# A change to a kernel

A Trainium2 kernel in raw Bass. Each change is traced through the code before it is run; then its result is given, and at the end why.

## The inputs

From the reference program:

~~~python
kernel_name = 'mk_recurrent_d1_jaxref_r4_177763'
_drawn_inputs = setup_inputs
def setup_inputs(seed: int=0):
    np.random.seed(seed)
    _w = jnp.asarray
    def _L0_attn_setup():
        import jax, jax.numpy as jnp
        import numpy as np
        D_INNER = 512
        D_STATE = 16
        DT_RANK = 128
        BATCH = 2
        SEQLEN = 512
        key = jax.random.key(seed)
        ks = jax.random.split(key, 5)
        x = jax.random.normal(ks[0], (BATCH, SEQLEN, D_INNER), dtype=jnp.float32)
        x_proj_w = jax.random.normal(ks[1], (DT_RANK + 2 * D_STATE, D_INNER), dtype=jnp.float32) * (1.0 / np.sqrt(D_INNER))
        dt_proj_w = jax.random.normal(ks[2], (D_INNER, DT_RANK), dtype=jnp.float32) * (1.0 / np.sqrt(DT_RANK))
        dt_proj_b = jax.random.normal(ks[3], (D_INNER,), dtype=jnp.float32) * 0.1
        a_init = jnp.broadcast_to(jnp.arange(1, D_STATE + 1, dtype=jnp.float32)[None, :], (D_INNER, D_STATE))
        A_log = jnp.log(a_init)
        D_param = jnp.ones((D_INNER,), dtype=jnp.float32)
        return {'x': x, 'x_proj_w': x_proj_w, 'dt_proj_w': dt_proj_w, 'dt_proj_b': dt_proj_b, 'A_log': A_log, 'D_param': D_param}
    _L0_attn_in = _L0_attn_setup()
    def _L0_ffn_setup():
        import jax, jax.numpy as jnp
        import numpy as np
        N, S, D = (8, 512, 512)
        O = 512
        E = 8
        K = 2
        key = jax.random.key(seed)
        ks = jax.random.split(key, 5)
        scale_in = 1.0 / np.sqrt(D)
        x = jax.random.normal(ks[0], (N, S, D), dtype=jnp.float32)
        gate_w = jax.random.uniform(ks[1], (D, E), dtype=jnp.float32, minval=-scale_in, maxval=scale_in)
        gate_b = jax.random.uniform(ks[2], (E,), dtype=jnp.float32, minval=-scale_in, maxval=scale_in)
        expert_w = jax.random.uniform(ks[3], (E, D, O), dtype=jnp.float32, minval=-scale_in, maxval=scale_in)
        expert_b = jax.random.uniform(ks[4], (E, O), dtype=jnp.float32, minval=-scale_in, maxval=scale_in)
        return {'x': x, 'gate_w': gate_w, 'gate_b': gate_b, 'expert_w': expert_w, 'expert_b': expert_b}
    _L0_ffn_in = _L0_ffn_setup()
    _d = {'L0_attn_x': _L0_attn_in['x'], 'L0_attn_x_proj_w': _L0_attn_in['x_proj_w'], 'L0_attn_dt_proj_w': _L0_attn_in['dt_proj_w'], 'L0_attn_dt_proj_b': _L0_attn_in['dt_proj_b'], 'L0_attn_A_log': _L0_attn_in['A_log'], 'L0_attn_D_param': _L0_attn_in['D_param'], 'L0_ffn_gate_w': _L0_ffn_in['gate_w'], 'L0_ffn_gate_b': _L0_ffn_in['gate_b'], 'L0_ffn_expert_w': _L0_ffn_in['expert_w'], 'L0_ffn_expert_b': _L0_ffn_in['expert_b']}
    _x0 = _d['L0_attn_x']
    _d['L0_attn_x'] = jax.random.normal(jax.random.fold_in(jax.random.key(seed), 1), (16, 512, 512), dtype=_x0.dtype)
    del _x0
    return _d
def setup_inputs(seed=0):
    import zlib
    import numpy as np
    out = dict(_drawn_inputs(seed))
    spreads = {'L0_attn_D_param': (1.0, 0.2)}
    factors = {}
    for name, (base, spread) in spreads.items():
        noise = np.random.default_rng([zlib.crc32(name.encode()), seed]).standard_normal(out[name].shape)
        drawn = base * np.exp(spread * noise) if base else spread * noise
        out[name] = jnp.asarray(drawn.astype(out[name].dtype))
    for name, factor in factors.items():
        out[name] = (out[name] * factor).astype(out[name].dtype)
    return out
~~~

## The kernel

This version passes the check below. Parts that the changes do not touch are left out, as marked.

~~~python
from contextlib import ExitStack
import concourse.bass as bass
from concourse import mybir
ALU = mybir.AluOpType
ACT = mybir.ActivationFunctionType
AXIS = mybir.AxisListType
F32 = mybir.dt.float32
F32R = mybir.dt.float32r
U32 = mybir.dt.uint32
P = 128
LN_EPS = 1e-5
DA_BANKS = 3
AGAIN = 59
D_SLOTS = 4
DBX_PAIRS = 4
QUAD = 4
STEPS = {0: "Z1", 9: "Z2", 16: "NT0", 18: "NT1", 20: "NT2", 23: "NT3", 25: "NX0", 27: "NX1", 30: "Z3",
         37: "NK", 41: "NR", 43: "NS", 46: "NZ0"}
FIRST_STEPS = {0: "Z1", 9: "Z2", 21: "NT0", 23: "NT1", 25: "NT2", 27: "NT3", 29: "NX0", 31: "NX1", 33: "Z3",
               40: "NK", 45: "NR", 46: "NS", 50: "NZ0"}
LEAD_STEPS = ["NT0", "NT1", "NT2", "NT3", "NX0", "NX1", "NR", "NS", "NZ0", "NK"]
ORDER = list(STEPS.values())
COPY_AT = {6: "Z1", 15: "Z2", 22: "NT0", 24: "NT1", 25: "NT2", 28: "NT3", 31: "NX0", 34: "NX1", 37: "Z3",
           46: "NR", 48: "NS", 51: "NZ0"}
FIRST_COPY_AT = {6: "Z1", 15: "Z2", 27: "NT0", 29: "NT1", 31: "NT2", 33: "NT3", 35: "NX0", 37: "NX1", 39: "Z3",
                 51: "NR", 52: "NS", 56: "NZ0"}
DELTA_AT = {10: "Z1", 19: "Z2", 41: "Z3", 55: "NZ0"}
FIRST_DELTA_AT = {10: "Z1", 19: "Z2", 43: "Z3", 60: "NZ0"}
FRONT = {"sum": (2, 3, 4, 4), "mean": 5, "square": (5, 7, 10, 11), "root": 12, "step": (13, 14, 15),
         "apply": (16, 17, 18, 18), "gate": 34, "rank": 40}
FIRST_FRONT = {"sum": (9, 10, 11, 12), "mean": 13, "square": (13, 14, 15, 16), "root": 16, "step": (17, 18, 19),
               "apply": (19, 19, 20, 20), "gate": 37, "rank": 44}
XD_AT = {62: 0, 14: 1, 32: 2, 47: 3}
XD_ADD_AT = 1
POOL_C = (2, 2, 1, 0)
TILES = 15
TILE_AT = {j: i for i, j in enumerate((8, 11, 15, 18, 22, 26, 29, 33, 36, 40, 44, 47, 51, 54, 58))}
FIRST_TILE_AT = {14 + (i * 34) // 10: i for i in range(TILES)}
LAST_TILE_AT = {5 + (i * 34) // 10: i for i in range(TILES)}
TURN_LEAD = 4
EVAC_LAG = 1
RELU_LAG = 6
BUSY_UNITS = range(16, 35)
LOAD_LAG = EVAC_LAG
STORE_LAG = 1
ROWS_AT = (61, 63)
SEND_AT = (11, 11)
COPY_Y_AT = {26: 0, 41: 1, 57: 2, 8: 3}
SIG_AT = ((28, 29, 30), (43, 44, 45), (58, 59, 60), (9, 11, 12))
LAST_SIG_AT = ((27, 28, 29), (43, 44, 45), (47, 48, 49), (51, 53, 54))
FIRST_AT = {3: (0, 1), 4: (2,), 6: (3,)}
SECOND_AT = {5: (0,), 6: (1,), 8: (2, 3)}
SCATTER_AT = {11: (0, 1, 2), 12: (3, 4, 5), 13: (6, 7)}
FIRST_SCATTER_AT = {12: (0, 1, 2), 13: (3, 4, 5), 14: (6, 7)}
def build(nc, x, xw, dw, db, alog, dpar, gw, gb, ew, eb, out):
    B, T, D = x.shape
    R = dw.shape[0]
    N = alog.shape[2]
    E = gw.shape[1]
    DT, TT = D // P, T // P
    UNITS = DT * N
    NQ = N // QUAD
    QUADS = DT * NQ
    NPAIR = N // 2
    PROJ = R + 2 * N + E
    BLK = 2 * TT
    WRING = 3
    CONST = 5 + TILES + E
    CONST_P = CONST + E + 4
    ND = [QUAD - POOL_C[q % NQ] for q in range(QUADS)]
    DVE_C = sum(ND)
    POOL_QUADS = [q for q in range(QUADS) if POOL_C[q % NQ]]
    PQ = len(POOL_QUADS) // DT
    ctx = ExitStack()
    with ctx:
        def sb(name, shape, dt=F32):
            return ctx.enter_context(nc.sbuf_tensor(name, shape, dt))
        def psum(name, shape):
            return ctx.enter_context(nc.psum_tensor(name, shape, F32))
        def sem(name):
            return ctx.enter_context(nc.semaphore(name))
        bc_dram = nc.dram_tensor("bc_rows", (B, 2 * N * T), F32, kind="Internal").ap()
        xs_dram = [nc.dram_tensor(f"xs_rows{i}", (TILES * P, D), F32, kind="Internal").ap() for i in range(2)]
        ys_dram = [nc.dram_tensor(f"ys_rows{i}", (TILES * P, D), F32, kind="Internal").ap() for i in range(2)]
# ... lines 85 to 87 left out
        z_ps = psum("z_ps", [P, D])
        proj_ps = psum("proj_ps", [P, T])
        ident = sb("ident", [P, P])
        tri = sb("tri", [P, P])
        ones = sb("ones", [P, E])
# ... lines 93 to 123 left out
        delta = sb("delta", [P, 2, T])
        u_sb = sb("u_sb", [P, 2, T])
        xD = sb("xD", [P, T])
        tok = sb("tok", [P, TT, PROJ])
# ... lines 128 to 175 left out
        sp_step = sem("sp_step")
        sp_ready = sem("sp_ready")
        sp_max = sem("sp_max")
        d_sum = sem("d_sum")
        u_ready = sem("u_ready")
        xd_ready = sem("xd_ready")
# ... lines 182 to 209 left out
        def from_start(count):
            return max(count, 0) if isinstance(count, int) else count
        def is_last(b):
            return isinstance(b, int) and b == B - 1
        def is_first(b):
            return isinstance(b, int) and b == 0
        def is_second(b):
            return isinstance(b, int) and b == 1
        def step_no(b, name):
            if b is None:
                return LEAD_STEPS.index(name)
            order = [s for s in ORDER if s[0] != "N"] if is_last(b) else ORDER
            return b * len(ORDER) + (len(LEAD_STEPS) + order.index(name))
        def next_step(b, name):
            return step_no(None, name) if is_first(b) else step_no(b - 1, name)
        def steps_at(b):
            return FIRST_STEPS if is_first(b) else STEPS
        def front_at(b):
            return FIRST_FRONT if is_first(b) else FRONT
        def tiles_at(b):
            return FIRST_TILE_AT if is_first(b) else LAST_TILE_AT if is_last(b) else TILE_AT
        def relus_at(b):
            return {j + RELU_LAG + (j in BUSY_UNITS): i for j, i in tiles_at(b).items()}
        def relus_before(b):
            return {} if is_first(b) else relus_at(b - 1)
        def copies_at(b):
            return FIRST_COPY_AT if is_first(b) else COPY_AT
        def deltas_at(b):
            return FIRST_DELTA_AT if is_first(b) else DELTA_AT
        def sig_at(b):
            return LAST_SIG_AT if is_last(b) else SIG_AT
        def delta_step(b, dt):
            return next_step(b, "NZ0") if dt == 0 else step_no(b, f"Z{dt}")
        def bank_of(j):
            return (j if j <= AGAIN else j - 1) % DA_BANKS
        def back(j):
            return next(i for i in range(1, UNITS) if bank_of((j - i) % UNITS) == bank_of(j))
        def on_dve(j):
            return j % QUAD < ND[j // QUAD]
        def dve_no(b, j):
            return b * DVE_C + (sum(ND[:j // QUAD]) + j % QUAD)
        def quad_no(b, q):
            return b * len(POOL_QUADS) + POOL_QUADS.index(q)
        def z_in_y(b, tt):
            return not is_last(b) and not (isinstance(b, int) and b == B - 2 and tt >= 2)
        def z_buf(b, tt):
            if is_last(b):
                return (proj_ps[:], xt_ps[:].rearrange("p c q -> p (c q)"), z_ps[:],
                        y_ps[:, 0].rearrange("p t q -> p (t q)"))[tt]
            if not z_in_y(b, tt):
                return proj_ps[:]
            return y_ps[:, tt % 2].rearrange("p t q -> p (t q)")
        def pair_no(b, k):
            return b * (UNITS // 2) + k
        def tile_no(b, i):
            return b * TILES + i
        def in_ring(pair, par, i):
            return pair * TILES + (par * TILES + i) // 2
        block = ctx.enter_context(nc.Block())
        def over_batches(body):
            for b in range(B):
                body(b, b % 2, b // 2)
        @block.sync
        def _(sp):
            def load_x(b):
                if b > 0:
                    sp.wait_ge(proj_done, next_step(b - 1, "NT3") + 1)
                    sp.wait_ge(sorted_st, b * BLK * 16)
                sp.dma_start(xn[:], x[b].rearrange("(t p) d -> p t d", p=P)).then_inc(x_in, 16)
            def zero_rows(i):
                for t in range(0, TILES, TT):
                    n = min(TT, TILES - t)
                    sp.dma_start(xs_dram[i][t * P:(t + n) * P, :].rearrange("(t p) d -> p t d", p=P),
                                 acc[:, 0:n, :]).then_inc(zero_st[i], 16)
            def send_bc(b):
                sp.wait_ge(proj_used, next_step(b, "NS") + 1)
                sp.dma_start(bc_dram[bass.ds(b, 1), :].rearrange("a (r t) -> (a r) t", t=T),
                             bc_row[:]).then_inc(bc_out, 16)
            def load_bc(b, dst, row, n, done):
                src = bc_dram[bass.ds(b, 1), row * T:(row + n) * T].rearrange("a f -> (a f)").partition_broadcast(P)
                sp.dma_start(dst.rearrange("p n t -> p (n t)"), src).then_inc(done, 16)
            def load_b(b, q):
                load_bc(b, b_sb[:, q * QUAD:(q + 1) * QUAD, :], q * QUAD, QUAD, b_in[q])
            def load_c(b, q):
                load_bc(b, c_sb[:, q * QUAD:q * QUAD + ND[q], :], N + q * QUAD, ND[q], c_in[q])
            def load_cp(b, q):
                load_bc(b, c_sb[:, q * QUAD + ND[q]:(q + 1) * QUAD, :], N + q * QUAD + ND[q], QUAD - ND[q], cp_in[q])
            def next_b(b, q):
                sp.wait_ge(dbx_ready, pair_no(b, 2 * (QUADS - NQ + q) + 1) + 1)
                load_b(b + 1, q)
            def next_c(b, q):
                sp.wait_ge(p_ready, dve_no(b, UNITS - N + q * QUAD + ND[q] - 1) + 1)
                load_c(b + 1, q)
            def next_cp(b, q):
                sp.wait_ge(pp_ready, quad_no(b, QUADS - NQ + q) + 1)
                load_cp(b + 1, q)
            def load_w(b, i):
                g = tile_no(b, i)
                sp.wait_ge(tiles_ready, b + 1)
                sp.wait_ge(z_done, from_start(g - WRING + 1))
                e = sp.value_load(expert_u[0:1, b % 2, i:i + 1], min_val=0, max_val=E - 1)
                sp.dma_start(w_sb[:, i % WRING], ew[bass.ds(e, 1)].rearrange("a (c k) o -> k (a c) o", k=P)
                             ).then_inc(w_in[i % WRING], 16)
            def load_xo(b, tt):
                sp.wait_ge(out_sum, from_start(b * TT + tt - 1))
                sp.dma_start(xo[:, tt % 2], x[b, tt * P:(tt + 1) * P, :]).then_inc(xo_in[tt % 2], 16)
            def store_out(b, tt):
                sp.wait_ge(out_sum, b * TT + tt + 1)
                sp.dma_start(out[b, tt * P:(tt + 1) * P, :], acc[:, tt]).then_inc(out_st[tt], 16)
            def load_first_rows(i):
                sp.wait_ge(sorted_st, BLK * 16)
                sp.dma_start(xs[:, i], xs_dram[0][i * P:(i + 1) * P, :]).then_inc(xs_in[i], 16)
# ... lines 322 to 345 left out
            for b in range(B):
                nxt = b < B - 1
                for i in range(TILES):
# ... lines 349 to 356 left out
                    if b > 0:
# ... lines 358 to 365 left out
                        if i == 11:
                            store_out(b - 1, 1)
                            if not nxt:
                                load_xo(b - 1, 3)
                    if nxt:
# ... lines 371 to 383 left out
                        if i == 14:
# ... lines 385 to 391 left out
                            next_cp(b, 2)
                    elif i == 13:
                        store_out(b - 1, 2)
                        load_xo(b, 0)
# ... lines 396 to 404 left out
        def _(pool):
            nc.gpsimd.memset(ident[:], 0.0).then_inc(const_p, 1)
            nc.gpsimd.memset(pick_f[:], 0.0).then_inc(const_p, 1)
            nc.gpsimd.memset(tri[:], 1.0).then_inc(const_p, 1)
# ... lines 409 to 436 left out
            def times_c_quad(b, q):
                no = quad_no(b, q)
                if q < NQ:
                    pool.wait_ge(cp_in[q], (b + 1) * 16)
                pool.wait_ge(scanned, b * UNITS + (q + 1) * QUAD)
                pool.wait_ge(pp_used, from_start(no - 1))
                n, c, slot = (q % NQ) * QUAD + ND[q], QUAD - ND[q], POOL_QUADS.index(q) % 2
                nc.gpsimd.tensor_tensor(pp_sb[:, slot, 0:c], h_sb[:, slot, 0:c], c_sb[:, n:n + c, :],
                                        ALU.mult).then_inc(pp_ready, 1)
# ... lines 446 to 467 left out
            def gather_second(b, par, tts):
                for tt in tts:
                    pool.wait_ge(acc_in[tt], b * 32 + 16)
                for tt in tts:
                    nc.gpsimd.indirect_dma_start(
                        acc[:, tt, :], None, ys_dram[par],
                        bass.IndirectOffsetOnAxis(ap=row_u[:, par, TT + tt:TT + tt + 1], axis=0),
                        compute_op=ALU.add).then_inc(acc_in[tt], 16)
            def batch(b, par, pair):
                before = pair if par else pair - 1
                for j in range(QUADS):
                    dbx_pair(b, 2 * j)
                    dbx_pair(b, 2 * j + 1)
                    if is_first(b) and j == 1:
                        scatter(0, 0, range(BLK))
                    if j - 2 in POOL_QUADS:
                        times_c_quad(b, j - 2)
                    elif j - 2 + QUADS in POOL_QUADS and not is_first(b):
                        times_c_quad(b - 1, j - 2 + QUADS)
                    if not is_first(b):
                        if j in FIRST_AT:
                            gather_first(b - 1, 1 - par, before, FIRST_AT[j])
                        if j in SECOND_AT:
                            gather_second(b - 1, 1 - par, SECOND_AT[j])
                    at = FIRST_SCATTER_AT if is_first(b) else SCATTER_AT
                    if not is_last(b) and j in at:
                        scatter(b + 1, 1 - par, at[j])
                    if is_last(b) and j == QUADS - 1:
                        gather_first(b, par, pair, range(TT))
            over_batches(batch)
# ... lines 498 to 502 left out
        def _(act):
            LN_PARTS = ("sum", "mean", "square0", "square1", "square2", "square3", "var", "log", "root", "root2", "error", "factor", "rstd", "shift")
            def ln_no(b, part):
                return 2 + (b - 1) * len(LN_PARTS) + LN_PARTS.index(part) + 1
            def ln_sum(b, tt):
                act.wait_ge(x_in, (b + 1) * 16)
                done = nc.scalar.activation(xn[:, tt, :], xn[:, tt, :], ACT.Copy, accum_out=x_sum[:, tt:tt + 1])
                if tt == TT - 1:
                    done.then_inc(ln_act, 1)
            def ln_mean(b):
                act.wait_ge(ln_act, ln_no(b, "sum"))
                nc.scalar.activation(x_neg[:], x_sum[:], ACT.Copy, scale=-1.0 / D).then_inc(ln_act, 1)
            def ln_square(b, tt):
                act.wait_ge(ln_act, ln_no(b, "square0") + tt - 1)
                act.wait_ge(hot_ready, b)
                nc.scalar.activation(tok[:].rearrange("p t r -> p (t r)")[:, 0:D], xn[:, tt, :], ACT.Square,
                                            bias=x_neg[:, tt:tt + 1], accum_out=x_sq[:, tt:tt + 1]).then_inc(ln_act, 1)
            def ln_rsqrt(b):
                act.wait_ge(ln_act, ln_no(b, "square3"))
                nc.scalar.activation(x_var[:], x_sq[:], ACT.Identity, scale=1.0 / D, bias=eps[:, 0:1]).then_inc(ln_act, 1)
                act.wait_ge(ln_act, ln_no(b, "var"))
                nc.scalar.activation(rstd[:], x_var[:], ACT.Ln).then_inc(ln_act, 1)
                act.wait_ge(ln_act, ln_no(b, "log"))
                nc.scalar.activation(rstd[:], rstd[:], ACT.Exp, scale=-0.5).then_inc(ln_act, 1)
# ... lines 527 to 550 left out
            def ln_root(b):
                act.wait_ge(bn_done, b * 6 + 2)
                nc.scalar.activation(rstd[:], mv[:, :, 1], ACT.Ln, bias=eps[:, 0:1]).then_inc(ln_act, 1)
                act.wait_ge(ln_act, b * 2 + 1)
                nc.scalar.activation(rstd[:], rstd[:], ACT.Exp, scale=-0.5).then_inc(ln_act, 1)
            def ln_apply(b, tt):
                if is_first(b):
                    act.wait_ge(bn_done, 6)
                else:
                    act.wait_ge(ln_act, ln_no(b, "shift"))
                nc.scalar.activation(xn[:, tt, :], xn[:, tt, :], ACT.Identity, scale=rstd[:, tt:tt + 1],
                                     bias=shift[:, tt:tt + 1]).then_inc(xn_ready, 1)
            def copy_t(b, par, dt, no):
                act.wait_ge(proj_done, no + 1)
                if dt == 0:
                    act.wait_ge(u_ready, from_start((b - 1) * DT))
                    act.wait_ge(xd_ready, from_start((b - 1) * DT))
                nc.scalar.activation(xT[:, par, dt, :], proj_ps[:], ACT.Copy).then_inc(proj_used, 1)
            def copy_tok(b, pair, no):
                act.wait_ge(proj_done, no + 1)
                act.wait_ge(hot_ready, b)
                nc.scalar.activation(tok[:, 2 * pair:2 * pair + 2, :],
                                     proj_ps[:, 0:2 * PROJ].rearrange("p (t r) -> p t r", r=PROJ),
                                     ACT.Copy).then_inc(proj_used, 1)
            def copy_dun(no):
                act.wait_ge(proj_done, no + 1)
                nc.scalar.activation(dun[:], proj_ps[:], ACT.Copy).then_inc(proj_used, 1)
            def copy_bc(b, no):
                act.wait_ge(proj_done, no + 1)
                act.wait_ge(bc_out, b * 16)
                nc.scalar.activation(bc_row[:], proj_ps[0:2 * N, :], ACT.Copy).then_inc(proj_used, 1)
            def softplus(b, dt, no, part):
                k = b * DT + dt
                bias = db_sb[:, dt:dt + 1]
                exp_part = u_sb[:, dt % 2, :]
                if part == 0:
                    act.wait_ge(proj_done, no + 1)
                    act.wait_ge(dbx_ready, from_start((k - 1) * NPAIR))
                    nc.scalar.activation(exp_part, proj_ps[:], ACT.Abs, bias=bias).then_inc(sp_step, 1)
                    nc.scalar.activation(proj_ps[:], proj_ps[:], ACT.Relu, bias=bias).then_inc(sp_max, 1)
                if part == 1:
                    act.wait_ge(sp_step, k * 2 + 1)
                    nc.scalar.activation(exp_part, exp_part, ACT.Exp, scale=-1.0).then_inc(sp_step, 1)
                if part == 2:
                    act.wait_ge(sp_step, k * 2 + 2)
                    nc.scalar.activation(exp_part, exp_part, ACT.Ln, bias=1.0).then_inc(sp_ready, 1)
            def keep_delta(b, dt):
                act.wait_ge(u_ready, b * DT + dt + 1)
                nc.scalar.activation(delta[:, dt % 2, :], proj_ps[:], ACT.Copy).then_inc(proj_used, 1)
            def times_d(b, par, dt):
                act.wait_ge(proj_used, next_step(b, f"NT{dt}") + 1)
                act.wait_ge(xd_used, b * DT + dt)
                nc.scalar.activation(xD[:], xT[:, par, dt, :], ACT.Copy,
                                     scale=dpar_sb[:, dt:dt + 1]).then_inc(xd_ready, 1)
# ... lines 605 to 617 left out
            def copy_y(b, par, dt):
                k = b * DT + dt
                act.wait_ge(p_used, dve_no(b, dt * N + N - QUAD + ND[dt * NQ + NQ - 1] - 1) + 1)
                act.wait_ge(pp_used, (k + 1) * PQ)
                act.wait_ge(out_sum, from_start((b - 1) * TT))
                nc.scalar.activation(s_sb[:, par, :, dt * P:(dt + 1) * P], y_ps[:, dt % 2],
                                     ACT.Copy).then_inc(y_used, 1)
            def keep_turned(b, par, i):
                g = tile_no(b, i)
                act.wait_ge(xt_done, g + 1)
                act.wait_ge(z_done, from_start(g - 1))
                nc.scalar.activation(xsT[:, (par * TILES + i) % 2], xt_ps[:], ACT.Copy).then_inc(xst_ready, 1)
            def tile_relu(b, par, pair, i):
                slot = (par * TILES + i) % 2
                act.wait_ge(z_done, tile_no(b, i) + 1)
                act.wait_ge(ys_out[slot], in_ring(pair, par, i) * 16)
                nc.scalar.activation(r_sb[:, slot], z_ps[:], ACT.Relu, scale=0.5).then_inc(r_ready, 1)
            def load_rows(b, par, i):
                slot = (par * TILES + i) % 2
                act.wait_ge(xt_done, from_start(tile_no(b, i) - 1))
                if i < 2:
                    act.wait_ge(sorted_st, (b + 1) * BLK * 16)
                nc.scalar.dma_start(xs[:, slot], xs_dram[par][i * P:(i + 1) * P, :]).then_inc(xs_in[slot], 16)
            def store_rows(b, par, i):
                slot = (par * TILES + i) % 2
                act.wait_ge(r_ready, tile_no(b, i) + 1)
                if i == 0:
                    for tt in range(TT):
                        act.wait_ge(acc_in[tt], from_start((b - 1) * 32))
                nc.scalar.dma_start(ys_dram[par][i * P:(i + 1) * P, :], r_sb[:, slot]).then_inc(ys_out[slot], 16)
            def sigmoid(b, tt, part):
                c = b * TT * 2 + tt * 2
                z = z_buf(b, tt)
                if part == 0:
                    act.wait_ge(y_used, b * DT + DT if is_last(b) else b * DT + DT + 1 + (tt if z_in_y(b, tt) else 0))
                    act.wait_ge(acc_in[tt], (b + 1) * 32)
                    if not is_last(b) or tt == 0:
                        act.wait_ge(out_sum, from_start(b * TT + tt))
                    nc.scalar.activation(z, acc[:, tt], ACT.Exp, scale=-1.0).then_inc(sig_step, 1)
# ... lines 657 to 673 left out
            for pair in range(2):
                copy_tok(0, pair, step_no(None, f"NX{pair}"))
            copy_dun(step_no(None, "NR"))
            copy_bc(0, step_no(None, "NS"))
            for part in range(3):
                softplus(0, 0, step_no(None, "NZ0"), part)
            keep_delta(0, 0)
            times_d(0, 0, 0)
            act.wait_ge(a_ready, 1)
            def batch(b, par, pair):
                nxt = not is_last(b)
                front, sig = front_at(b), sig_at(b)
                tiles, relus, before = tiles_at(b), relus_at(b), relus_before(b)
                copies, deltas = copies_at(b), deltas_at(b)
                for j in range(UNITS):
                    if j - LOAD_LAG in tiles and tiles[j - LOAD_LAG] + 2 < TILES:
# ... lines 690 to 709 left out
                    for tt in range(TT):
                        if j == front["apply"][tt] and nxt:
                            ln_apply(b + 1, tt)
                    name = copies.get(j)
                    if name and (nxt or name[0] != "N"):
                        no = step_no(b, name)
                        if name[:2] == "NT":
                            copy_t(b + 1, 1 - par, int(name[2]), no)
                        elif name[:2] == "NX":
                            copy_tok(b + 1, int(name[2]), no)
                        elif name == "NR":
                            copy_dun(no)
                        elif name == "NS":
                            copy_bc(b + 1, no)
                    for part in range(3):
                        name = copies.get(j - part)
                        if name == "NZ0" and nxt:
                            softplus(b + 1, 0, step_no(b, name), part)
                        elif name and name[0] == "Z":
                            softplus(b, int(name[1]), step_no(b, name), part)
                    name = deltas.get(j)
                    if name == "NZ0" and nxt:
                        keep_delta(b + 1, 0)
                    elif name and name[0] == "Z":
                        keep_delta(b, int(name[1]))
                    if j in XD_AT and XD_AT[j] > 0:
                        times_d(b, par, XD_AT[j])
                    elif j in XD_AT and nxt:
                        times_d(b + 1, 1 - par, 0)
                    if j - EVAC_LAG in tiles:
# ... lines 740 to 744 left out
                    if j in COPY_Y_AT:
                        if COPY_Y_AT[j] < DT - 1:
                            copy_y(b, par, COPY_Y_AT[j])
                        elif not is_first(b):
                            copy_y(b - 1, 1 - par, DT - 1)
                    for part in range(3):
                        for tt in range(TT - 1):
                            if j == sig[tt][part] and not is_first(b):
                                sigmoid(b - 1, tt, part)
                        if j == SIG_AT[TT - 1][part] and not is_first(b) and not is_second(b):
                            sigmoid(b - 2, TT - 1, part)
                        if j == LAST_SIG_AT[TT - 1][part] and is_last(b):
                            sigmoid(b - 1, TT - 1, part)
                    da_unit(b, j)
# ... lines 759 to 764 left out
        def _(dve):
            def ln_stats(b, tt):
                dve.wait_ge(x_in, (b + 1) * 16)
                nc.vector.bn_stats(stats[:, tt, :], xn[:, tt, :]).then_inc(bn_done if tt == TT - 1 else bn_part, 1)
            def ln_var(b):
                dve.wait_ge(bn_part, (b + 1) * (TT - 1))
                dve.wait_ge(bn_done, b * 6 + 1)
                nc.vector.memset(pad[:], 0.0)
                for tt in range(TT):
                    last = nc.vector.bn_aggr(mv[:, tt, :], stats[:, tt, :])
                last.then_inc(bn_done, 1)
            def ln_newton(b):
                dve.wait_ge(ln_act, b * 2 + 2)
                c = b * 6 + 2
                for tt in range(TT):
                    last = nc.vector.tensor_scalar(newt[:, tt:tt + 1], mv[:, tt, 1:2], LN_EPS, rstd[:, tt:tt + 1],
                                                   ALU.add, ALU.mult)
                last.then_inc(bn_done, 1)
                dve.wait_ge(bn_done, c + 1)
                for tt in range(TT):
                    last = nc.vector.tensor_scalar(newt[:, tt:tt + 1], newt[:, tt:tt + 1], rstd[:, tt:tt + 1], -0.5,
                                                   ALU.mult, ALU.mult)
                last.then_inc(bn_done, 1)
                dve.wait_ge(bn_done, c + 2)
                for tt in range(TT):
                    last = nc.vector.tensor_scalar(rstd[:, tt:tt + 1], newt[:, tt:tt + 1], 1.5, rstd[:, tt:tt + 1],
                                                   ALU.add, ALU.mult)
                last.then_inc(bn_done, 1)
                dve.wait_ge(bn_done, c + 3)
                for tt in range(TT):
                    last = nc.vector.tensor_scalar(shift[:, tt:tt + 1], mv[:, tt, 0:1], rstd[:, tt:tt + 1], -1.0,
                                                   ALU.mult, ALU.mult)
                last.then_inc(bn_done, 1)
            def delta_u(b, par, dt):
                k = b * DT + dt
                dve.wait_ge(sp_ready, k + 1)
                dve.wait_ge(sp_max, k + 1)
                nc.vector.tensor_tensor(proj_ps[:], proj_ps[:], u_sb[:, dt % 2, :], ALU.add).then_inc(d_sum, 1)
                dve.wait_ge(d_sum, k + 1)
                dve.wait_ge(proj_used, next_step(b, f"NT{dt}") + 1)
                nc.vector.tensor_tensor(u_sb[:, dt % 2, :], proj_ps[:], xT[:, par, dt, :],
                                        ALU.mult).then_inc(u_ready, 1)
            GATE_CHAIN = 3
            def gate(b):
                dve.wait_ge(proj_used, next_step(b, "NX1") + 1)
                c = b * GATE_CHAIN
                nc.vector.memset(pad[:], 0.0)
                for tt in range(TT):
                    last = nc.vector.max(top[:, tt, :], tok[:, tt, R + 2 * N:])
                last.then_inc(gate_step, 1)
                dve.wait_ge(gate_step, c + 1)
                nc.vector.memset(pad[:], 0.0)
                for tt in range(TT):
                    last = nc.vector.max_index(topi[:, tt, :], top[:, tt, :], tok[:, tt, R + 2 * N:])
                last.then_inc(gate_step, 1)
                dve.wait_ge(gate_step, c + 2)
                nc.vector.tensor_reduce(topf[:], topi[:, :, 0:2].unsqueeze(3), AXIS.X, ALU.max).then_inc(gate_step, 1)
                dve.wait_ge(gate_step, c + 3)
                for k in range(2):
                    for tt in range(TT):
                        last = nc.vector.tensor_scalar(hot[:, :, k * TT + tt], iota[:, 0:E + 1], topf[:, tt, k:k + 1], None,
                                                       ALU.is_equal)
                last.then_inc(hot_ready, 1)
            RANK_CHAIN = 9
            def rank(b, par):
                no = next_step(b, "NK")
                c = b * RANK_CHAIN
                within, total = proj_ps[:, 0:E * BLK], proj_ps[:, E * BLK:2 * E * BLK]
                incl, chosen = proj_ps[:, 2 * E * BLK:3 * E * BLK], proj_ps[:, 3 * E * BLK:4 * E * BLK]
                tiles_of, tiles_to = proj_ps[:, 4 * E * BLK:4 * E * BLK + E], proj_ps[:, 4 * E * BLK + E:4 * E * BLK + 2 * E]
                expert_of = proj_ps[:, 4 * E * BLK + 2 * E:4 * E * BLK + 2 * E + TILES]
                row_of = proj_ps[:, 4 * E * BLK + 4 * E:4 * E * BLK + 4 * E + BLK]
                flat = place[:].rearrange("p e k -> p (e k)")
                by_place = chosen.rearrange("p (e k) -> p e k", k=BLK)
                by_expert = incl.rearrange("p (e k) -> p e k", k=BLK)
                dve.wait_ge(proj_done, no + 1)
                nc.vector.tensor_tensor_scan(incl, seg[:], total, 0.0, ALU.mult, ALU.add).then_inc(rank_step, 1)
                dve.wait_ge(rank_step, c + 1)
                nc.vector.tensor_tensor(over[:], by_expert[:, :, BLK - 1].unsqueeze(2).to_broadcast([P, E, E]),
                                        thr[:].unsqueeze(1).to_broadcast([P, E, E]), ALU.is_gt).then_inc(rank_step, 1)
                dve.wait_ge(rank_step, c + 2)
                nc.vector.tensor_reduce(tiles_of, over[:], AXIS.X, ALU.add).then_inc(rank_step, 1)
                nc.vector.tensor_reduce(tiles_own[:], over[:], AXIS.X, ALU.add).then_inc(own_ready, 1)
                dve.wait_ge(rank_step, c + 3)
                nc.vector.tensor_tensor_scan(tiles_to, ones[:], tiles_of, 0.0, ALU.mult,
                                             ALU.add).then_inc(rank_step, 1)
                dve.wait_ge(rank_step, c + 4)
                dve.wait_ge(own_ready, b + 1)
                nc.vector.tensor_tensor(tiles_from[:], tiles_to, tiles_own[:], ALU.subtract).then_inc(rank_step, 1)
                nc.vector.tensor_tensor(upto[:], tiles_to.unsqueeze(1).to_broadcast([P, TILES, E]),
                                        iota[:].unsqueeze(2).to_broadcast([P, TILES, E]), ALU.is_le
                                        ).then_inc(rank_step, 1)
                dve.wait_ge(rank_step, c + 5)
                nc.vector.scalar_tensor_tensor(place[:], tiles_from[:].unsqueeze(2).to_broadcast([P, E, BLK]),
                                               float(P), by_expert, ALU.mult, ALU.add).then_inc(rank_step, 1)
                dve.wait_ge(rank_step, c + 7)
                nc.vector.tensor_tensor(flat, flat, total, ALU.subtract).then_inc(rank_step, 1)
                nc.vector.tensor_reduce(expert_of, upto[:], AXIS.X, ALU.add).then_inc(rank_step, 1)
                dve.wait_ge(rank_step, c + 8)
                nc.vector.tensor_tensor(chosen, flat, within, ALU.add).then_inc(place_sum, 1)
                dve.wait_ge(rank_step, c + 9)
                nc.vector.tensor_scalar(expert_of, expert_of, float(E - 1), None, ALU.min).then_inc(tiles_min, 1)
                dve.wait_ge(place_sum, b + 1)
                nc.vector.tensor_tensor(place[:], by_place, hot[:, 0:E, :], ALU.mult).then_inc(place_hot, 1)
                dve.wait_ge(tiles_min, b + 1)
                nc.vector.tensor_copy(expert_u[:, par, :], expert_of).then_inc(tiles_ready, 1)
                nc.vector.tensor_scalar(expert_hot[:, par, :], expert_of, pidx[:, 0:1], None,
                                        ALU.is_equal).then_inc(ehot_ready, 1)
                dve.wait_ge(place_hot, b + 1)
                nc.vector.tensor_reduce(row_of, place[:].rearrange("p e k -> p k e"), AXIS.X,
                                        ALU.add).then_inc(row_sum, 1)
                dve.wait_ge(row_sum, b + 1)
                for tt in range(TT):
                    dve.wait_ge(acc_in[tt], from_start((b - 1) * 32))
                nc.vector.tensor_copy(row_u[:, par, :], row_of).then_inc(rows_ready, 1)
                dve.wait_ge(rows_ready, b + 1)
                dve.wait_ge(ehot_ready, b + 1)
                nc.vector.memset(pad[:], 0.0).then_inc(proj_used, 1)
            def scan(b, j):
# ... lines 884 to 889 left out
                state = bank
                if not on_dve(j):
                    dve.wait_ge(pp_ready, from_start(quad_no(b, q) - 1))
                    state = h_sb[:, POOL_QUADS.index(q) % 2, r - ND[q], :]
                nc.vector.tensor_tensor_scan(state, bank, dbx[:, j // 2 % DBX_PAIRS, r % 2, :], 0.0,
                                             ALU.mult, ALU.add).then_inc(scanned, 1)
            def times_c(b, j):
                dt, n = j // N, j % N
                u = b * UNITS + j
                dve.wait_ge(scanned, u + 1)
                if dt == 0 and n % QUAD == 0:
                    dve.wait_ge(c_in[n // QUAD], (b + 1) * 16)
                dve.wait_ge(p_used, from_start(dve_no(b, j) - D_SLOTS + 1))
                nc.vector.tensor_tensor(p_sb[:, dve_no(0, j) % D_SLOTS, :], scan_ps[:, bank_of(j), :], c_sb[:, n, :],
                                        ALU.mult).then_inc(p_ready, 1)
            def combine(b, par, tt):
# ... lines 906 to 914 left out
                dve.wait_ge(xo_in[tt % 2], (b * 2 + tt // 2 + 1) * 16)
                nc.vector.tensor_tensor(acc[:, tt], z, xo[:, tt % 2], ALU.add).then_inc(out_sum, 1)
            nc.vector.memset(acc[:], 0.0).then_inc(acc_zero, 1)
            nc.vector.memset(eps[:], LN_EPS)
# ... lines 919 to 922 left out
            ln_newton(0)
            dve.wait_ge(a_exp, 1)
            nc.vector.tensor_scalar(a_sb[:], a_sb[:], -1.0, None, ALU.mult).then_inc(a_ready, 1)
            dve.wait_ge(const_p, CONST_P)
            nc.vector.scalar_tensor_tensor(pick_f[:], iota[:, 0:E], 1.0, pick_f[:], ALU.add, ALU.mult).then_inc(eb_step, 1)
            nc.vector.memset(eb_sb[:].bitcast(F32), 0.0).then_inc(eb_step, 1)
            dve.wait_ge(eb_step, 2)
            dve.wait_ge(w_const, 9 * 16)
            nc.vector.tensor_reduce(pidx[:], pick_f[:], AXIS.X, ALU.add).then_inc(eb_step, 1)
            for lo in (0, 32):
                nc.vector.tensor_copy(eb_sb[lo:lo + E, :], s_sb[lo:lo + E, 0, 0, :]).then_inc(eb_step, 1)
            dve.wait_ge(eb_step, 5)
            nc.vector.tensor_scalar(pidx[:], pidx[:], -1.0, None, ALU.add).then_inc(eb_step, 1)
            nc.vector.tensor_tensor(eb_sb[32:32 + E, :], s_sb[32:32 + E, 0, 0, :], eb_sb[32:32 + E, :].bitcast(F32),
                                    ALU.subtract).then_inc(eb_step, 1)
            gate(0)
            delta_u(0, 0, 0)
            dve.wait_ge(eb_step, 7)
            rank(0, 0)
            def batch(b, par, pair):
                nxt = not is_last(b)
                copies, front, sig = copies_at(b), front_at(b), sig_at(b)
                for j in range(UNITS):
                    scan(b, j)
                    if j >= 1 and on_dve(j - 1):
                        times_c(b, j - 1)
                    if j == 0 and not is_first(b):
                        times_c(b - 1, UNITS - 1)
                    if nxt:
                        if j == front["gate"]:
                            gate(b + 1)
                        if j == front["rank"]:
                            rank(b + 1, 1 - par)
                    name = copies.get(j - 1)
                    if name and name[0] == "Z":
                        delta_u(b, par, int(name[1]))
                    if name == "NZ0" and nxt:
                        delta_u(b + 1, 1 - par, 0)
                    for tt in range(TT - 1):
                        if j == sig[tt][2] and not is_first(b):
                            combine(b - 1, 1 - par, tt)
                    if j == SIG_AT[TT - 1][2] and not is_first(b) and not is_second(b):
                        combine(b - 2, par, TT - 1)
                    if j == LAST_SIG_AT[TT - 1][2] and is_last(b):
                        combine(b - 1, 1 - par, TT - 1)
            over_batches(batch)
            times_c(B - 1, UNITS - 1)
            for tt in range(TT):
                combine(B - 1, 1, tt)
        @block.tensor
        def _(pe):
            def bank_free(no):
                pe.wait_ge(proj_used, no)
            def turn_x(b, dt, no):
                bank_free(no)
                if dt == 0:
                    pe.wait_ge(xn_ready, (b + 1) * TT)
                for tt in range(TT):
                    last = nc.tensor.matmul(proj_ps[:, tt * P:(tt + 1) * P], xn[:, tt, dt * P:(dt + 1) * P],
                                            ident[:], start=True, stop=True, is_transpose=True)
                last.then_inc(proj_done, 1)
            def x_proj_gate(par, half, no):
                bank_free(no)
                for tt in (2 * half, 2 * half + 1):
                    for c in range(DT):
                        last = nc.tensor.matmul(proj_ps[:, (tt % 2) * PROJ:(tt % 2 + 1) * PROJ],
                                                xT[:, par, c, tt * P:(tt + 1) * P], xwg_sb[:, c, :],
                                                start=(c == 0), stop=(c == DT - 1), skip_group_check=True)
                    last = nc.tensor.matmul(proj_ps[:, (tt % 2) * PROJ + R + 2 * N:(tt % 2 + 1) * PROJ],
                                            ones[0:1, 0:1].to_broadcast([1, P]), gb_sb[0:1, :],
                                            start=False, stop=True, skip_group_check=True)
                last.then_inc(proj_done, 1)
            def turn_tok(lo, hi, no):
                bank_free(no)
                for tt in range(TT):
                    last = nc.tensor.matmul(proj_ps[0:hi - lo, tt * P:(tt + 1) * P], tok[:, tt, lo:hi],
                                            ident[:], start=True, stop=True, is_transpose=True)
                last.then_inc(proj_done, 1)
            def count_rows(b, no):
                bank_free(no)
                pe.wait_ge(hot_ready, b + 1)
                flat = hot[:, 0:E, :].rearrange("p e k -> p (e k)")
                nc.tensor.matmul(proj_ps[:, 0:E * BLK], tri[:], flat, start=True, stop=True)
                nc.tensor.matmul(proj_ps[:, E * BLK:2 * E * BLK], ones[:, 0:1].to_broadcast([P, P]), flat,
                                 start=True, stop=True).then_inc(proj_done, 1)
            def dt_proj(dt, no):
                bank_free(no)
                nc.tensor.matmul(proj_ps[:], dw_sb[:, dt * P:(dt + 1) * P], dun[:],
                                 start=True, stop=True).then_inc(proj_done, 1)
            def turn_rows(b, par, pair, i):
                g = tile_no(b, i)
                slot = (par * TILES + i) % 2
                pe.wait_ge(xs_in[slot], (in_ring(pair, par, i) + 1) * 16)
                pe.wait_ge(xst_ready, g)
                for c in range(DT):
                    last = nc.tensor.matmul(xt_ps[:, c, :], xs[:, slot, c * P:(c + 1) * P], ident[:],
                                            start=True, stop=True, is_transpose=True)
                last.then_inc(xt_done, 1)
            def tile(b, par, i):
                g = tile_no(b, i)
                slot = (par * TILES + i) % 2
                pe.wait_ge(xst_ready, g + 1)
                pe.wait_ge(w_in[i % WRING], (b * (TILES // WRING) + i // WRING + 1) * 16)
                if i == 0:
                    pe.wait_ge(ehot_ready, b + 1)
                    if is_first(b):
                        pe.wait_ge(eb_step, 7)
                pe.wait_ge(r_ready, g)
                for c in range(DT):
                    nc.tensor.matmul(z_ps[:], xsT[:, slot, c, :], w_sb[:, i % WRING, c, :],
                                     start=(c == 0), stop=False)
                nc.tensor.matmul(z_ps[:], expert_hot[:, par, i:i + 1].to_broadcast([P, P]), eb_sb[:],
                                 start=False, stop=True).then_inc(z_done, 1)
            def add_y(b, j):
                dt, n = j // N, j % N
                k = b * DT + dt
                y = y_ps[:, dt % 2]
                if n == 0:
                    pe.wait_ge(y_used, from_start(k - 1))
                    pe.wait_ge(out_sum, from_start((b - 2) * TT + TT - 1 + dt))
                pe.wait_ge(p_ready, dve_no(b, j) + 1)
                slot = dve_no(0, j) % D_SLOTS
                for tt in range(TT):
                    last = nc.tensor.matmul(y[:, tt, :], p_sb[:, slot, tt * P:(tt + 1) * P], ident[:],
                                            start=(n == 0 and tt == 0), stop=False, is_transpose=True,
                                            skip_group_check=True)
                last.then_inc(p_used, 1)
                if n == XD_ADD_AT:
                    pe.wait_ge(xd_ready, k + 1)
                    for tt in range(TT):
                        last = nc.tensor.matmul(y[:, tt, :], xD[:, tt * P:(tt + 1) * P], ident[:],
                                                start=False, stop=False, is_transpose=True,
                                                skip_group_check=True)
                    last.then_inc(xd_used, 1)
            def add_y_quad(b, q):
                y = y_ps[:, (q // NQ) % 2]
                pe.wait_ge(pp_ready, quad_no(b, q) + 1)
                for i in range(QUAD - ND[q]):
                    for tt in range(TT):
                        last = nc.tensor.matmul(y[:, tt, :],
                                                pp_sb[:, POOL_QUADS.index(q) % 2, i, tt * P:(tt + 1) * P], ident[:],
                                                start=False, stop=(q % NQ == PQ - 1 and i == QUAD - ND[q] - 1),
                                                is_transpose=True, skip_group_check=True)
                last.then_inc(pp_used, 1)
            def steps_for(name, b, par, no):
                if name[:2] == "NT":
                    turn_x(b, int(name[2]), no)
                elif name[:2] == "NX":
                    x_proj_gate(par, int(name[2]), no)
                elif name == "NR":
                    turn_tok(0, R, no)
                elif name == "NS":
                    turn_tok(R, R + 2 * N, no)
                elif name == "NK":
                    count_rows(b, no)
                elif name == "NZ0":
                    dt_proj(0, no)
            pe.wait_ge(const_p, CONST_P)
            for name in LEAD_STEPS:
                if name == "NX0":
                    pe.wait_ge(w_const, 9 * 16)
                steps_for(name, 0, 0, step_no(None, name))
            def batch(b, par, pair):
                steps, tiles = steps_at(b), tiles_at(b)
                for j in range(UNITS):
                    name = steps.get(j)
                    if name and name[0] == "N":
                        if not is_last(b):
                            steps_for(name, b + 1, 1 - par, step_no(b, name))
                    elif name:
                        dt_proj(int(name[1]), step_no(b, name))
                    if j + TURN_LEAD in tiles:
                        turn_rows(b, par, pair, tiles[j + TURN_LEAD])
                    if j in tiles:
                        tile(b, par, tiles[j])
                    if on_dve(j):
                        add_y(b, j)
                    if j % QUAD == 2:
                        q = j // QUAD - 2
                        if q in POOL_QUADS:
                            add_y_quad(b, q)
                        elif q + QUADS in POOL_QUADS and not is_first(b):
                            add_y_quad(b - 1, q + QUADS)
            over_batches(batch)
            for q in (QUADS - 2, QUADS - 1):
                if q in POOL_QUADS:
                    add_y_quad(B - 1, q)
_SHAPES = {"out": (16, 512, 512)}
def kernel(L0_attn_x, L0_attn_x_proj_w, L0_attn_dt_proj_w, L0_attn_dt_proj_b, L0_attn_A_log, L0_attn_D_param,
           L0_ffn_gate_w, L0_ffn_gate_b, L0_ffn_expert_w, L0_ffn_expert_b):
    import numpy as np
    import concourse.bacc as bacc
    from concourse import mybir as mb
    from concourse.bass_utils import run_bass_kernel_spmd
    def lay(a):
        return np.ascontiguousarray(a)
    def by_tile(a):
        a = np.asarray(a)
        return lay(np.moveaxis(a.reshape(a.shape[0] // 128, 128, *a.shape[1:]), 0, 1))
    arrays = {
        "x": lay(L0_attn_x),
        "xw": lay(np.asarray(L0_attn_x_proj_w).T),
        "dw": lay(np.asarray(L0_attn_dt_proj_w).T),
        "db": by_tile(L0_attn_dt_proj_b),
        "alog": by_tile(L0_attn_A_log),
# ... lines 1128 to 1132 left out
    }
    nc = bacc.Bacc("TRN2", target_bir_lowering=False, num_devices=1, dynamic_dma_scratch_size=4096)
    args = [nc.dram_tensor(f"in_{n}", a.shape, mb.dt.from_np(a.dtype), kind="ExternalInput").ap()
            for n, a in arrays.items()]
    out = nc.dram_tensor("out", _SHAPES["out"], mb.dt.float32, kind="ExternalOutput").ap()
# ... lines 1138 to 1141 left out
~~~

## The check

Each version is built for the chip and then run in the instruction-level simulator with its race detector on. The run must end, and the outputs must be finite and agree with the reference within bounds. A version can fail by a data race, a semaphore race, a deadlock, NaN or inf, wrong values, a read of memory that it has not written, or a refusal by the build. The simulator fills memory that was never written with NaN and refuses most reads of bytes that still belong to an earlier tile.

## Change 1, to the kernel above

~~~diff
--- before.py
+++ after.py
@@ -797,9 +797,6 @@
                 last.then_inc(bn_done, 1)
             def delta_u(b, par, dt):
                 k = b * DT + dt
-                dve.wait_ge(sp_ready, k + 1)
-                dve.wait_ge(sp_max, k + 1)
-                nc.vector.tensor_tensor(proj_ps[:], proj_ps[:], u_sb[:, dt % 2, :], ALU.add).then_inc(d_sum, 1)
                 dve.wait_ge(d_sum, k + 1)
                 dve.wait_ge(proj_used, next_step(b, f"NT{dt}") + 1)
                 nc.vector.tensor_tensor(u_sb[:, dt % 2, :], proj_ps[:], xT[:, par, dt, :],
@@ -953,7 +950,7 @@
                             gate(b + 1)
                         if j == front["rank"]:
                             rank(b + 1, 1 - par)
-                    name = copies.get(j - 1)
+                    name = copies.get(j - 2)
                     if name and name[0] == "Z":
                         delta_u(b, par, int(name[1]))
                     if name == "NZ0" and nxt:
@@ -1009,6 +1006,12 @@
                 bank_free(no)
                 nc.tensor.matmul(proj_ps[:], dw_sb[:, dt * P:(dt + 1) * P], dun[:],
                                  start=True, stop=True).then_inc(proj_done, 1)
+            def add_log(b, dt):
+                k = b * DT + dt
+                pe.wait_ge(sp_ready, k + 1)
+                pe.wait_ge(sp_max, k + 1)
+                nc.tensor.matmul(proj_ps[:], ident[:], u_sb[:, dt % 2, :], start=False, stop=True,
+                                 skip_group_check=True).then_inc(d_sum, 1)
             def turn_rows(b, par, pair, i):
                 g = tile_no(b, i)
                 slot = (par * TILES + i) % 2
@@ -1081,6 +1084,8 @@
             for name in LEAD_STEPS:
                 if name == "NX0":
                     pe.wait_ge(w_const, 9 * 16)
+                if name == "NK":
+                    add_log(0, 0)
                 steps_for(name, 0, 0, step_no(None, name))
             def batch(b, par, pair):
                 steps, tiles = steps_at(b), tiles_at(b)
@@ -1091,6 +1096,11 @@
                             steps_for(name, b + 1, 1 - par, step_no(b, name))
                     elif name:
                         dt_proj(int(name[1]), step_no(b, name))
+                    name = copies_at(b).get(j - 1)
+                    if name and name[0] == "Z":
+                        add_log(b, int(name[1]))
+                    elif name == "NZ0" and not is_last(b):
+                        add_log(b + 1, 0)
                     if j + TURN_LEAD in tiles:
                         turn_rows(b, par, pair, tiles[j + TURN_LEAD])
                     if j in tiles:
~~~

### Trace

1. The diff, hunk by hunk.
 - `delta_u`: the two waits on `sp_ready` and `sp_max` and the vector add into `proj_ps` with its `d_sum` increment are removed. The wait `d_sum >= k + 1` stays.
 - Vector `batch`: `delta_u` moves from `copies.get(j - 1)` to `copies.get(j - 2)`, one unit later.
 - Tensor: a new `add_log(b, dt)` multiplies `ident` by `u_sb[:, dt % 2, :]` into `proj_ps` with `start=False`, and increments `d_sum`.
 - Tensor lead: `add_log(0, 0)` is issued just before `NK`.
 - Tensor `batch`: `add_log` is issued at `copies_at(b).get(j - 1)`, after the `steps` dispatch and before `turn_rows`, `tile` and `add_y`.

2. Operands of the new matmul. `ident` is [128, 128] F32 and `u_sb[:, dt % 2, :]` is [128, 512] F32, both in SBUF. The output is `proj_ps` [128, 512], 2 KiB per partition, one bank. With `ident` stationary, the product is the moving operand itself, so the log part is added row for row. The shapes and memories are legal. `ident` is written by Pool, and the tensor queue passes `const_p >= CONST_P` before any step.

3. Does `start=False` accumulate onto what ScalarE wrote? `dt_proj` writes all 512 columns and 128 partitions with `start=True`, which sets every bit. ScalarE then rewrites `proj_ps` in place with `Relu`. The Trainium skill's PSUM page states that ScalarE writes neither set nor clear the bits, and that a following matmul without the first flag adds where the bit is set. No tensor instruction touches `proj_ps` between `dt_proj` and `add_log`, provided each bank turn is kept. The sum is therefore relu plus log, as the removed vector add formed it.

4. Ordering around the moved add. `add_log` waits `sp_ready >= k + 1` (the `Ln` has written `u_sb`) and `sp_max >= k + 1` (the `Relu` has written `proj_ps`). `delta_u` then waits `d_sum >= k + 1` before it reads `proj_ps` and overwrites `u_sb`, so the two waits removed from the vector queue are covered through `d_sum`. `keep_delta` reads `proj_ps` only after `u_ready >= k + 1`. No unordered pair shows here.

5. `d_sum` counts. There is one increment per `add_log`: `(0, 0)` in the lead, then dt 1, 2, 3 and the next batch's dt 0. That is the same order as k = 0, 1, 2, 3, 4, on one queue. The counts agree with `k + 1`.

6. The lead. `LEAD_STEPS` ends `NR, NS, NZ0, NK`. `NZ0` is number 8 and issues `dt_proj(0, 8)`; `add_log(0, 0)` follows. ScalarE runs `softplus(0, 0, 8, part)`, whose `dbx_ready` wait is clamped to 0. Then `sp_ready` = 1, `add_log` gives `d_sum` = 1, `delta_u(0, 0, 0)` gives `u_ready` = 1, and `keep_delta(0, 0)` raises `proj_used` to 9. `NK` is number 9 and waits for 9. This closes, since `add_log` stands ahead of `NK`.

7. First trip in batch 0, `Z1`. `FIRST_STEPS` issues it at 0, and `FIRST_COPY_AT` starts softplus at 6, so part 2 is at ScalarE's unit 8. `add_log(0, 1)` is at tensor unit 7. Tensor unit 7 waits for ScalarE unit 8, whose softplus stands before that unit's `da_unit`. The body of `da_unit` is left out. With three banks, unit 7 reuses the bank of unit 4, whose vector work needs only tensor units already issued. `delta_u` is at vector unit 8 and `keep_delta` at ScalarE unit 10. Tensor unit 9 then holds `Z2`, which waits for `keep_delta`; `add_log` was issued two units earlier. It closes.

8. Second trip in batch 0, `Z2`: step at 9, copy at 15, `add_log` at 16. The next tensor step is `NT0` at 21 in `FIRST_STEPS`. `add_log` comes first, so this closes too.

9. Third trip in batch 0, `Z3`: step at 33, `FIRST_COPY_AT` 39, so `add_log(0, 3)` falls at j = 40. `FIRST_STEPS` also has `40: "NK"`. Which is issued first on the tensor queue? The unit body begins with `name = steps.get(j)` and runs `steps_for("NK", 1, 1, no)`; only afterwards does it read `copies_at(b).get(j - 1)`. `NK` is therefore ahead of `add_log(0, 3)`.

10. What `NK` waits for. `step_no(0, "NK")` is 0 + 10 + index 9 = 19, and `count_rows` opens with `bank_free(no)`, that is `proj_used >= 19`. `Z3` is number 10 + 8 = 18. Each step gives back the bank with one increment: ten from the lead, then `Z1`, `Z2`, `NT0` to `NT3`, `NX0`, `NX1` make 18. The nineteenth is `Z3`'s own, from `keep_delta(0, 3)` at ScalarE's unit 43. Later increments cannot stand in for it, because their steps come behind `NK` on the tensor queue.

11. Following the chain. `keep_delta(0, 3)` waits `u_ready >= 4`. That increment is in `delta_u(0, 1 or 0, 3)`, which waits `d_sum >= 4`. The only remaining increment of `d_sum` is in `add_log`, and the fourth is `add_log(0, 3)`, queued behind `NK`. In the kernel before the change the vector engine itself formed `d_sum` from ScalarE's signals, so this loop did not exist. Could the tensor queue pull `add_log` ahead? The tensor engine page says matmuls start and complete in program order, and only weight loads are pulled ahead. The cycle is closed: `NK` waits `keep_delta`, which waits `delta_u`, which waits `add_log`, which waits behind `NK`.

12. Other places, briefly. In the middle batches `COPY_AT` 15 puts `Z2`'s `add_log` at 16, and `STEPS` has `16: "NT0"`, whose `bank_free` needs `Z2`'s bank turn: the same cycle. `Z3` there is copy 37, `add_log` 38, `NK` 37: `NK` is even a unit ahead. `NZ0` at copy 51 puts `add_log` at 52, with no later step in the batch, so it closes.

13. Weighing. The arithmetic, the written bits and the data ordering of the new matmul hold. The cycle at unit 40 of batch 0 depends on no timing and is met in the first batch. The left-out lines cannot supply the fourth `d_sum` increment ahead of `NK`, as the printed diff places the tensor calls. The forecast is a deadlock.

Verdict before the run: it deadlocks (chance of passing: 3 in 100).

### Result

The version deadlocked.

~~~text
DeadlockException: Deadlock detected!
simulate(): machine quiescent with 6 timeline(s) still parked — deadlock:
  Core 0: PE waits for ACT, ACT waits for DVE, DVE waits for PE.
  Core 0: PE is stuck at I-22102 (EventSemaphore, just before kernel.py:1002): proj_used (Sem146) is 18 and must be >= 19. ACT I-7770 (Activation, kernel.py:599) would add 1, but ACT is stuck at it; 189 more instructions would add to it.
  Core 0: ACT is stuck at I-7770 (Activation, kernel.py:599): u_ready (Sem151) is 3 and must be >= 4. DVE I-15162 (TensorTensor, kernel.py:802) would add 1, but comes 1 instruction after I-15161, where DVE is stuck; 60 more instructions would add to it.
  Core 0: DVE is stuck at I-15161 (EventSemaphore, just before kernel.py:802): d_sum (Sem150) is 3 and must be >= 4. PE I-22107 (Matmult, kernel.py:1013) would add 1, but comes 4 instructions after I-22102, where PE is stuck; 60 more instructions would add to it.
  Core 0: SP is stuck at I-271 (TensorLoad, kernel.py:310): z_done (Sem175) is 8 and must be >= 9. PE I-22126 (Matmult, kernel.py:1037) would add 1, but comes 19 instructions after I-22102, where PE is stuck; 231 more instructions would add to it.
  Core 0: PL is stuck at I-4770 (EventSemaphore, just before kernel.py:434): u_ready (Sem151) is 3 and must be >= 4. DVE I-15162 (TensorTensor, kernel.py:802) would add 1, but comes 1 instruction after I-15161, where DVE is stuck; 60 more instructions would add to it.
~~~

## Trying a fix

Steps 9 to 12 found it. `PE` parks in `NK` with `proj_used` at 18 of 19, `ACT` in `keep_delta` with `u_ready` at 3 of 4, and `DVE` on `d_sum` at 3 of 4, whose fourth increment is `add_log(0, 3)`, behind `NK`. Both middle-batch collisions need mending too: `NT0` at 16 and `NK` at 37.

~~~diff
--- before.py
+++ after.py
@@ -16,5 +16,5 @@
 QUAD = 4
 STEPS = {0: "Z1", 9: "Z2", 16: "NT0", 18: "NT1", 20: "NT2", 23: "NT3", 25: "NX0", 27: "NX1", 30: "Z3",
-         37: "NK", 41: "NR", 43: "NS", 46: "NZ0"}
+         38: "NK", 41: "NR", 43: "NS", 46: "NZ0"}
 FIRST_STEPS = {0: "Z1", 9: "Z2", 21: "NT0", 23: "NT1", 25: "NT2", 27: "NT3", 29: "NX0", 31: "NX1", 33: "Z3",
                40: "NK", 45: "NR", 46: "NS", 50: "NZ0"}
@@ -1091,4 +1091,9 @@
                 steps, tiles = steps_at(b), tiles_at(b)
                 for j in range(UNITS):
+                    name = copies_at(b).get(j - 1)
+                    if name and name[0] == "Z":
+                        add_log(b, int(name[1]))
+                    elif name == "NZ0" and not is_last(b):
+                        add_log(b + 1, 0)
                     name = steps.get(j)
                     if name and name[0] == "N":
@@ -1097,9 +1102,4 @@
                     elif name:
                         dt_proj(int(name[1]), step_no(b, name))
-                    name = copies_at(b).get(j - 1)
-                    if name and name[0] == "Z":
-                        add_log(b, int(name[1]))
-                    elif name == "NZ0" and not is_last(b):
-                        add_log(b + 1, 0)
                     if j + TURN_LEAD in tiles:
                         turn_rows(b, par, pair, tiles[j + TURN_LEAD])
~~~

`add_log` now precedes `NK` at 40 in batch 0, `NT0` at 16 and `NK` at 38 in the middle batches. `ORDER` keeps its sequence, so every bank count stays. `NK` at 38 still precedes `rank` at 40, and waits for ScalarE's unit 41 from one unit later than before. The remaining risks are a wait in a left-out line, and a written-bit or race finding on the accumulation that the deadlock hid. Both look small. Chance of passing: 85 in 100.

The patched version passed the check.

The run confirms that no cycle is left in any batch and that the accumulation passes the race and value checks; the patched version was not run on a chip. The patch cures the fault and keeps the add on the tensor queue. It gives up one unit of lead of the middle `NK` over `rank`, two units in place of three. Neither hunk was run alone. No further place to mend shows in the printed tables.

## Why change 1 failed

The deciding rule is from the code: each step waits in `bank_free` until the step before it has given back the bank, so everything on that path must be issued ahead of it on the in-order tensor queue. The skill's tensor page adds that matmuls stay in program order. Before the change the vector engine formed the sum, so no part of a step's bank turn stood behind the next step on that queue. By the code, the new order alone would leave the middle `NK` at 37 ahead of `add_log` at 38, and the moved entry alone would leave batch 0's cycle (neither run).

A chip would hang too (not run): no increment can reach the semaphores.

The trace in hindsight. The forecast of a deadlock was right. Steps 9 to 11 decided it, and the message confirms them. Step 11 left one argument open, "`delta_u(0, 1 or 0, 3)`"; in batch 0 `par` is 0. Step 7 rested partly on the left-out body of `da_unit`; the run settles it, since `d_sum` reached 3, so the turns of `Z1` and `Z2` got through. The second fault, in step 12, was not reached by the failing run. The patched version does not have it, because `add_log` now goes before `NT0` at 16 and `NK` stands at 38, behind the `add_log` of the same unit.

To carry over. When work that frees a shared bank moves onto the in-order queue whose later steps wait for that bank, check in each schedule table that it is issued before the next waiting step, including the order inside one loop body when both fall on the same unit.
